# A change to a kernel

A Trainium2 kernel in raw Bass. Each change is traced through the code before it is run; then its result is given, and at the end why.

## The inputs

The reference program's inputs, by name, type and shape:

~~~text
x: float32 [6250, 256]
src: int32 [200000]
dst: int32 [200000]
edge_attr_128: float32 [200000, 128]
node_vec1: float32 [6250, 1]
node_vec1_n2: float32 [6250, 1]
L0_gnn_z_in: float32 [512, 256]
L0_gnn_z_out: float32 [512, 256]
L0_gnn_W_cent: float32 [1, 256]
L0_gnn_b_cent: float32 [256]
L0_gnn_W_vor: float32 [1, 256]
L0_gnn_b_vor: float32 [256]
L0_gnn_W_sum: float32 [128, 256]
L0_gnn_b_sum: float32 [256]
L0_ffn_router_w: float32 [8, 256]
L0_ffn_w1: float32 [8, 256, 256]
L0_ffn_b1: float32 [8, 256]
L0_ffn_w2: float32 [8, 256, 256]
L0_ffn_b2: float32 [8, 256]
L1_gnn_Wq: float32 [256, 256]
L1_gnn_bq: float32 [256]
L1_gnn_Wk: float32 [256, 256]
L1_gnn_bk: float32 [256]
L1_gnn_Wv: float32 [256, 256]
L1_gnn_bv: float32 [256]
L1_gnn_Wo: float32 [256, 256]
L1_gnn_bo: float32 [256]
L1_ffn_Wr: float32 [256, 8]
L1_ffn_br: float32 [8]
L1_ffn_W1: float32 [8, 256, 512]
L1_ffn_b1: float32 [8, 512]
L1_ffn_W2: float32 [8, 512, 256]
L1_ffn_b2: float32 [8, 256]
L1_ffn_gamma: float32 [256]
L1_ffn_beta: float32 [256]
~~~

## The kernel

This version passes the check below. Parts that the changes do not touch are left out, as marked.

~~~python
from contextlib import ExitStack
import concourse.bass as bass
from concourse import mybir
F32 = mybir.dt.float32
BF16 = mybir.dt.bfloat16
I32 = mybir.dt.int32
U32 = mybir.dt.uint32
ALU = mybir.AluOpType
ACT = mybir.ActivationFunctionType
AX = mybir.AxisListType
P = 128
N = 6250
E = 200000
D = 256
# ... lines 15 to 18 left out
NC = NB // CB
CN = CB * P
HEADS = 8
HD = D // HEADS
HW = HD + 1
KW = D + HEADS * HW
SW = HEADS * HW + HEADS
BIG = 1.0e30
NE = 8
# ... lines 28 to 52 left out
S = 4
L2 = 1712
RP = L2 // S
ROWS = P * RP
RB = 4
SB = RB * S
B2 = RP // RB
RING2 = 3
RINGK = 4
# ... lines 62 to 73 left out
    def then(self, ins):
        self.add(ins)
        self.wait()
# ... lines 77 to 81 left out
def allocate(nc, ctx):
# ... lines 83 to 85 left out
    m.sem = lambda name: ctx.enter_context(nc.semaphore(name))
    m.sort_sems = [m.sem(name) for name in ("sort_steps", "sort_turned", "sort_halves")]
    m.bank = [ctx.enter_context(nc.psum_tensor(f"bank{k}", [P, 512], F32)) for k in range(8)]
    m.iota = sb("iota", [P, P])
    m.pidx = sb("pidx", [P, 1])
    m.ident = sb("ident", [P, P])
# ... lines 92 to 125 left out
    def __init__(self, bufs, bits, places, before=None):
# ... lines 127 to 146 left out
    bank = plan.places
# ... lines 148 to 227 left out
def sort_tensor(pe, m, plan, s_step, s_turn):
    bank, per = plan.places, plan.bw // P
    for j in range(7):
        x = plan.buf(plan.flipped(j))
        pe.wait_ge(s_step, plan.base + plan.flipped(j))
        for b in range(plan.banks):
            for q in range(per * b, per * (b + 1)):
                tr = pe.transpose(bank[b][:, (q % per) * P:(q % per + 1) * P], x[:, q * P:(q + 1) * P], m.ident[:, :])
# ... lines 236 to 238 left out
        for b in plan.order():
            for q in range(per * b, per * (b + 1)):
                tr = pe.transpose(bank[b][:, (q % per) * P:(q % per + 1) * P], x[:, q * P:(q + 1) * P], m.ident[:, :])
            tr.then_inc(s_turn, 1)
def sort_scalar(act, nc, plan, half, s_turn, s_half):
    bank, nb, bw = plan.places, plan.banks, plan.bw
# ... lines 245 to 254 left out
def layout_first(m):
# ... lines 256 to 295 left out
    z.tmp, at = cut(m.big, at, 2, NB)
# ... lines 297 to 341 left out
def sort_edges_by_source(nc, m, t, w, z, f):
# ... lines 343 to 348 left out
    with nc.Block() as block:
        @block.gpsimd
        def _(pool):
# ... lines 352 to 354 left out
            st.add(pool.memset(m.ident[:, :], 0.0))
            st.add(pool.memset(m.ones[:, :], 1.0))
            st.wait()
            pool.affine_select(out=m.ident[:, :], in_=m.ident[:, :], compare_op=ALU.not_equal, fill=1.0,
# ... lines 359 to 433 left out
def tail_groups(dve, v, st, q, last, bank, s_need, s_turned, s_look, done=0):
# ... lines 435 to 438 left out
    st.then(v.scalar_tensor_tensor(out=q.rep, in0=q.same, scalar=0.5, in1=q.cont, op0=ALU.is_lt, op1=ALU.mult))
# ... lines 440 to 449 left out
def attribute_sums(nc, m, t, w, z, f):
    sem, bank = m.sem, m.bank
# ... lines 452 to 467 left out
    with nc.Block() as block:
        @block.gpsimd
        def _(pool):
# ... lines 471 to 491 left out
            for q in z.tails:
                pool.indirect_dma_start(out=q.main, out_offset=None, in_=t["sums"][:, :],
                                        in_offset=bass.IndirectOffsetOnAxis(ap=q.row_i, axis=0)).then_inc(s_main, 16)
            pool.wait_ge(s_fix, NP1)
            for h, q in enumerate(z.tails):
                pool.indirect_dma_start(out=t["sums"][:, :], out_offset=bass.IndirectOffsetOnAxis(ap=q.to_i, axis=0),
# ... lines 498 to 500 left out
        def _(sp):
            sp.dma_start(t["sums"][PLACES:SUMROWS, :].rearrange("(p k) f -> p (k f)", p=43), z.zeros[0:43, 0:3 * FE]).then_inc(s_trash, 16)
# ... lines 503 to 521 left out
        def shadow(dve, v, st):
# ... lines 523 to 571 left out
            st.then(v.tensor_scalar(z.nrow_i[0:64, :], src, float(S - 1), None, ALU.add))
# ... lines 573 to 593 left out
            pad, gap = z.tmp[:, 0, :], z.tmp[:, 1, :]
# ... lines 595 to 606 left out
            st.add(v.scalar_tensor_tensor(out=pad, in0=rows, scalar=float(S), in1=deg, op0=ALU.mult, op1=ALU.subtract))
# ... lines 608 to 636 left out
            st.add(v.tensor_scalar(z.rowi, z.t2[:, 0:L2:S], 18, None, ALU.logical_shift_right))
# ... lines 638 to 659 left out
        def _(dve):
# ... lines 661 to 674 left out
            for b in range(B1):
                r = b % RING1
                dve.wait_ge(s_g[r], 16 * GB * (b // RING1 + 1))
                for k in range(GB):
# ... lines 679 to 681 left out
                    own = sum_of(k)
                    if c in PART_START[1:]:
                        st.then(v.tensor_copy(z.saved[:, PART_START.index(c) - 1], sum_of(GB - 1)))
                    if c in PART_START:
                        scan.then(v.tensor_copy(own, z.rows[:, r, k, :]))
                        continue
                    scan.then(v.scalar_tensor_tensor(out=own, in0=sum_of((k - 1) % GB), scalar=z.goes1[:, c:c + 1],
# ... lines 689 to 700 left out
        def _(pe):
# ... lines 702 to 706 left out
            for u in range(2 * HB):
                r, k = u % RING_OH, u // HB
                pe.wait_ge(s_oh, u + 1)
                for j in range(GB):
                    part = sum(u * GB + j >= cut for cut in EDGE_CUT[1:NP1]) if k == 0 else 0
                    mm = pe.matmul(bank[4 + k][:, part * 64:part * 64 + 64], lhsT=z.onehots[r].lo[:, :, j], rhs=z.onehots[r].hi[:, :, j], start=False,
                                   stop=True, skip_group_check=True)
                mm.then_inc(s_ohfree, 1)
            pe.wait_ge(s_ohfree, 2 * HB)
            pe.transpose(bank[7][:, 0:64], m.ones[0:64, :], m.ident[0:64, 0:64]).then_inc(s_hist, 1)
            pe.wait_ge(s_pre, 1)
            for k in range(NP1):
                tr = pe.transpose(bank[6][0:64, (1 + k) * P:(2 + k) * P], z.turned[:, k], m.ident[:, :])
# ... lines 720 to 724 left out
            for k, x in enumerate((*(z.cum[0:64, i] for i in range(NP1 + 1)), z.nrow[0:64, :])):
                tr = pe.transpose(bank[7][:, k * 64:(k + 1) * 64], x, m.ident[0:64, 0:64])
            tr.then_inc(s_turn5, 1)
            sort_tensor(pe, m, plan, s_step, s_turn)
            for h, q in enumerate(z.tails):
                pe.wait_ge(s_need, h + 1)
                pe.transpose(bank[6][:, 0:P], q.eq, m.ident[:, :]).then_inc(s_turned, 1)
# ... lines 732 to 734 left out
            for h, q in enumerate(z.tails):
                mm = pe.matmul(bank[7][:, h * P:(h + 1) * P], lhsT=q.eq, rhs=ends[h], start=True, stop=True, skip_group_check=True)
            mm.then_inc(s_prod, 1)
        @block.scalar
        def _(act):
            into = [t["sums"][P * at:P * (at + n), :].rearrange("(p k) f -> p k f", p=P) for at, n in zip(PART_START, PART_COLS)]
# ... lines 741 to 825 left out
def node_stage(nc, m, t, w, f):
# ... lines 827 to 837 left out
    kvo, at = cut(m.big, at, CB, KW)
# ... lines 839 to 872 left out
    with nc.Block() as block:
        @block.sync
        def _(sp):
# ... lines 876 to 888 left out
            for c in range(NC):
# ... lines 890 to 894 left out
                put(sp.dma_start(t["kv"][c * CN:(c + 1) * CN, :].rearrange("(b p) d -> p b d", p=P), kvo), s["kv_stored"])
# ... lines 896 to 900 left out
        def _(pool):
            def gather(c):
                for h in range(NP1):
                    for b in range(CB):
                        col = slice(c * CB + b, c * CB + b + 1)
                        pool.indirect_dma_start(out=sg[:, h, b, :], out_offset=None, in_=t["sums"][:, :],
# ... lines 907 to 930 left out
        def _(dve):
            v = nc.vector
            pre = Steps(dve, s["node_setup_steps"])
            pre.add(v.memset(kvo[:, :, D:KW].rearrange("p b (h w) -> p b h w", w=HW)[:, :, :, HD], 1.0))
# ... lines 935 to 1018 left out
            def combine(c):
                own = comb[:, c % 2]
# ... lines 1021 to 1024 left out
                st.add(v.tensor_tensor(own, m.iota[:, None, 0:NE].to_broadcast([P, CB, NE]),
# ... lines 1026 to 1028 left out
                st.add(v.tensor_tensor(own, own, wts[:, 2].unsqueeze(2).to_broadcast([P, CB, NE]), ALU.mult))
                st.then(v.tensor_tensor(comb2, comb2, wts[:, 1].unsqueeze(2).to_broadcast([P, CB, NE]), ALU.mult))
                v.tensor_tensor(own, own, comb2, ALU.add).then_inc(s["combine_ready"], 1)
# ... lines 1032 to 1046 left out
            def project(c, b):
# ... lines 1048 to 1055 left out
                v.tensor_tensor(kvo[:, b, D:KW].rearrange("p (h w) -> p h w", w=HW)[:, :, 0:HD],
# ... lines 1057 to 1126 left out
        def _(pe):
# ... lines 1128 to 1138 left out
            def turn(x, j):
                bank = for_scalar()
                for k in range(2):
                    for b in pairs(j):
                        tr = pe.transpose(bank[:, (2 * k + b % 2) * P:(2 * k + b % 2 + 1) * P], x[:, b, k * P:(k + 1) * P], m.ident[:, :])
# ... lines 1144 to 1154 left out
            def turn_sums(c):
                pe.wait_ge(s["sums_masked"], c + 1)
                for lo in (0, 4):
                    bank = for_scalar()
                    for b in range(lo, min(lo + 4, CB)):
                        tr = pe.transpose(bank[:, (b - lo) * P:(b - lo + 1) * P], sg[:, 0, b, :], m.ident[:, :])
                    tr.then_inc(s_af, 1)
                return to_act.n
            def project_sums(turned):
                pe.wait_ge(s_ar, turned)
                for j in range(4):
                    bank = for_vector()
                    for b in pairs(j):
                        mm = pe.matmul(bank[:, (b % 2) * D:(b % 2 + 1) * D], lhsT=sgT[:, b * P:(b + 1) * P], rhs=wsum,
                                       start=True, stop=True)
                    mm.then_inc(s_vf, 1)
            def logits(c, turned):
                pe.wait_ge(s_ar, turned)
                bank = for_vector()
                for b in range(CB):
                    for k in range(2):
                        mm = pe.matmul(bank[:, b * NE:(b + 1) * NE], lhsT=tT[:, c % 2, k, b * P:(b + 1) * P], rhs=router[:, k, :],
                                       start=(k == 0), stop=(k == 1))
                mm.then_inc(s_vf, 1)
            def turn_combine(c):
                pe.wait_ge(s["combine_ready"], c + 1)
                for lo in (0, 4):
                    bank = for_scalar()
                    for b in range(lo, min(lo + 4, CB)):
                        tr = pe.transpose(bank[0:NE, (b - lo) * P:(b - lo + 1) * P], comb[:, c % 2, b, :], m.ident[:, :])
                    tr.then_inc(s_af, 1)
                return to_act.n
            def biases(combined):
                pe.wait_ge(s_ar, combined)
                for j in range(4):
                    bank = for_vector()
                    for b in pairs(j):
                        mm = pe.matmul(bank[:, (b % 2) * D:(b % 2 + 1) * D], lhsT=combT[0:NE, b * P:(b + 1) * P], rhs=b2[0:NE, :],
                                       start=True, stop=True)
                    mm.then_inc(s_vf, 1)
            def hidden(c, e):
                for f in range(2):
                    for h in range(2):
                        bank = for_scalar()
                        for k in range(2):
                            mm = pe.matmul(bank[:, 0:CN // 2], lhsT=w1[:, k, e, f * P:(f + 1) * P],
                                           rhs=tT[:, c % 2, k, h * CN // 2:(h + 1) * CN // 2], start=(k == 0), stop=(k == 1))
                        mm.then_inc(s_af, 1)
                return to_act.n
            def expert(c, e, ready):
                pe.wait_ge(s_ar, ready)
                for j in range(4):
                    bank = for_vector()
                    for b in pairs(j):
                        for k in range(2):
                            mm = pe.matmul(bank[:, (b % 2) * D:(b % 2 + 1) * D], lhsT=hT[:, e % 2, k, b * P:(b + 1) * P],
                                           rhs=w2[:, k, e, :], start=(k == 0), stop=(k == 1))
                    mm.then_inc(s_vf, 1)
            def project(c, b):
                bank = for_vector()
                for k in range(2):
                    mm = pe.matmul(bank[:, 0:D], lhsT=tTb[:, k, b * P:(b + 1) * P], rhs=wqkv[:, k, 0, :], start=(k == 0), stop=(k == 1))
                mm.then_inc(s_vf, 1)
                bank = for_vector()
                for k in range(2):
                    mm = pe.matmul(bank[:, 0:2 * D], lhsT=tTb[:, k, b * P:(b + 1) * P],
                                   rhs=wqkv[:, k, 1:3, :].rearrange("p a d -> p (a d)"), start=(k == 0), stop=(k == 1))
                mm.then_inc(s_vf, 1)
# ... lines 1223 to 1227 left out
            for c in range(NC):
# ... lines 1229 to 1235 left out
                if after:
                    sums = turn_sums(c + 1)
# ... lines 1238 to 1241 left out
                if after:
                    project_sums(sums)
# ... lines 1244 to 1313 left out
                        a(hT[:, e % 2, f, h * CN // 2:(h + 1) * CN // 2], filled()[:, 0:CN // 2],
                          ACT.Gelu, bias=b1[:, 2 * e + f:2 * e + f + 1]).then_inc(s_ar, 1)
            act.wait_ge(s["node_setup_steps"], 2)
            act.wait_ge(f.loaded, LOADS)
            deviation(0, 0)
            copy_sums()
            sigmoids(0)
            deviation(1, 0)
            copy_turned(tT[:, 0], range(4))
            gelu(0)
            gap(0)
            copy_combine()
            for c in range(NC):
                before, after = c > 0, c + 1 < NC
                gelu(1)
                if before:
                    deviation(2, c - 1)
                if after:
                    deviation(0, c + 1)
                gelu(2)
                if before:
                    copy_turned(tTb, (0, 1))
                if after:
                    copy_sums()
                gelu(3)
                if before:
                    copy_turned(tTb, (2, 3))
                gelu(4)
                if after:
                    sigmoids(c + 1)
                gelu(5)
                if after:
                    deviation(1, c + 1)
                gelu(6)
                if after:
                    copy_turned(tT[:, (c + 1) % 2], range(4))
                gelu(7)
                if after:
                    gap(c + 1)
                if after:
                    gelu(0)
                    copy_combine()
            deviation(2, NC - 1)
            copy_turned(tTb, range(4))
def attention(nc, m, t):
    sem, bank = m.sem, m.bank
    kv, at = cut(m.big, 0, RINGK, SB, KW)
    qr, at = cut(m.big, at, RING2, RB, D)
    state, at = cut(m.big, at, RING2, RB, SW)
    peak, at = cut(m.big, at, 2, HEADS, RB + 1)
    fresh, at = cut(m.big, at, HEADS, RB + 1)
    settled, at = cut(m.big, at, 2, HEADS, RB + 1)
    breaks, at = cut(m.big, at, B2, HEADS, RB + 1, dt=BF16)
    links, at = cut(m.big, at, B2, HEADS, RB + 1, dt=BF16)
    score, at = cut(m.big, at, 2, SB, HEADS)
    drop, at = cut(m.big, at, 2, HEADS)
    alpha, at = cut(m.big, at, 2, HEADS)
    tmp, at = cut(m.big, at, HEADS * HW)
    q0, at = cut(m.big, at, D)
    eqT, at = cut(m.big, at, P)
    contb, at = cut(m.big, at, P)
    gmax, at = cut(m.big, at, HEADS)
    dtail, at = cut(m.big, at, 2, HEADS)
    wtail, at = cut(m.big, at, 2, HEADS)
    q, at = tail_layout(m, at, SW)
    s_g = [sem(f"kv_gathered{r}") for r in range(RINGK)]
    s_q = [sem(f"queries_loaded{r}") for r in range(RING2)]
    s_st = [sem(f"states_stored{r}") for r in range(RING2)]
    s_q0 = sem("first_queries")
    s_qry, s_prod, s_sco, s_max = sem("query_steps"), sem("products_ready"), sem("score_steps"), sem("maxima_steps")
    s_diff, s_prob, s_alpha = sem("differences_ready"), sem("weights_ready"), sem("decays_ready")
    s_peak, s_first, s_decay = sem("maxima_copied"), sem("last_maxima_copied"), sem("states_decayed")
    s_val, s_sum, s_upd, s_tmp = sem("values_ready"), sem("sums_ready"), sem("states_ready"), sem("update_steps")
    s_dve = sem("attention_steps")
    s_need, s_turned, s_look = sem("tail2_nodes_ready"), sem("tail2_nodes_turned"), sem("tail2_look_ready")
    s_found, s_cont, s_cturned = sem("tail2_rows_found"), sem("tail2_runs_ready"), sem("tail2_runs_turned")
    s_mturned, s_td, s_tw = sem("tail2_maxima_turned"), sem("tail2_differences"), sem("tail2_weights")
    s_scaled, s_tprod = sem("tail2_scaled"), sem("tail2_products")
    s_main, s_fix, s_fixed = sem("tail2_rows_loaded"), sem("tail2_rows_ready"), sem("tail2_rows_stored")
    def heads(x):
# ... lines 1394 to 1404 stand in the diff
    with nc.Block() as block:
        @block.gpsimd
        def _(pool):
            pool.indirect_dma_start(out=q0, out_offset=None, in_=t["qlin"][:, :],
                                    in_offset=bass.IndirectOffsetOnAxis(ap=m.q0idx[:, :], axis=0)).then_inc(s_q0, 16)
            for b in range(B2):
                r = b % RINGK
                for k in range(SB):
                    c = b * SB + k
                    if b >= RINGK and k % S == 0:
                        pool.wait_ge(s_sum, (b - RINGK) * RB + k // S + 1)
                    pool.indirect_dma_start(out=kv[:, r, k, :], out_offset=None, in_=t["kv"][:, :],
                                            in_offset=bass.IndirectOffsetOnAxis(ap=m.idx2[:, c:c + 1], axis=0)
                                            ).then_inc(s_g[r], 16)
            pool.wait_ge(s_look, 1)
            pool.indirect_dma_start(out=q.row_i, out_offset=None, in_=t["lastrow"][:, :],
                                    in_offset=bass.IndirectOffsetOnAxis(ap=q.look, axis=0)).then_inc(s_found, 16)
            pool.wait_ge(s_found, 16)
            for r in range(RING2):
                pool.wait_ge(s_st[r], 16 * len(range(r, B2, RING2)))
            pool.indirect_dma_start(out=q.main, out_offset=None, in_=t["st"][:, :],
                                    in_offset=bass.IndirectOffsetOnAxis(ap=q.row_i, axis=0)).then_inc(s_main, 16)
            pool.wait_ge(s_fix, 1)
            pool.indirect_dma_start(out=t["st"][:, :], out_offset=bass.IndirectOffsetOnAxis(ap=q.to_i, axis=0),
                                    in_=q.main, in_offset=None).then_inc(s_fixed, 16)
            pool.wait_ge(s_fixed, 16)
        @block.sync
        def _(sp):
            q_from = t["qrow"][0:ROWS, :].rearrange("(p k) d -> p k d", p=P)
            st_to = t["st"][0:ROWS, :].rearrange("(p k) d -> p k d", p=P)
            def load(b):
                sp.dma_start(qr[:, b % RING2], q_from[:, b * RB:(b + 1) * RB, :]).then_inc(s_q[b % RING2], 16)
            for b in range(RING2):
                load(b)
            for b in range(B2):
                if b + RING2 < B2:
                    sp.wait_ge(s_qry, (b + 1) * RB)
                    load(b + RING2)
                sp.wait_ge(s_upd, b + 1)
                sp.wait_ge(s_peak, b + 1)
                sp.dma_start(st_to[:, b * RB:(b + 1) * RB, :], state[:, b % RING2]).then_inc(s_st[b % RING2], 16)
        @block.vector
        def _(dve):
            v = nc.vector
            st = Steps(dve, s_dve)
            qs, sc, mx, up = Steps(dve, s_qry), Steps(dve, s_sco), Steps(dve, s_max), Steps(dve, s_tmp)
            st.add(v.memset(fresh[:, :, 0], -BIG))
            st.add(v.memset(breaks[:, :, :, 0], -3.0 * BIG))
            st.add(v.memset(links[:, :, :, RB], -3.0 * BIG))
            resets = m.reset[:, :].rearrange("p (b r) -> p b r", r=RB).unsqueeze(2).to_broadcast([P, B2, HEADS, RB])
            st.add(v.tensor_copy(breaks[:, :, :, 1:RB + 1], resets))
            st.add(v.tensor_copy(links[:, :, :, 0:RB], resets))
            st.add(v.memset(state[:, RING2 - 1, RB - 1, :], 0.0))
            st.wait()
            tail_groups(dve, v, st, q, last, bank[0], s_need, s_turned, s_look)
            st.then(v.tensor_scalar(eqT, bank[0][:, 0:P], last[:, 0:1], None, ALU.is_equal))
            v.tensor_copy(contb, q.cont.to_broadcast([P, P])).then_inc(s_cont, 1)
            dve.wait_ge(s_cturned, 1)
            st.then(v.tensor_tensor(eqT, eqT, bank[1][:, 0:P], ALU.mult))
            st.then(v.tensor_scalar(eqT, eqT, 1.0, BIG, ALU.subtract, ALU.mult))
            def update(b):
                r = b % RING2
                dve.wait_ge(s_decay, b + 1)
                for i in range(RB):
                    own = state[:, r, i, 0:HEADS * HW]
                    dve.wait_ge(s_sum, b * RB + i + 1)
# ... lines 1471 to 1480 stand in the diff
                    else:
                        up.then(ins)
            def queries(b):
                r = b % RING2
                dve.wait_ge(s_q[r], 16 * (b // RING2 + 1))
                if b == 0:
                    dve.wait_ge(s_q0, 16)
                    qs.then(v.tensor_copy(query(0, 0), q0))
                for k in range(max(b * RB, 1), (b + 1) * RB):
                    qs.then(v.scalar_tensor_tensor(out=query(k // RB, k % RB), in0=query((k - 1) // RB, (k - 1) % RB),
                                                   scalar=m.goes[:, k:k + 1], in1=qr[:, r, k % RB], op0=ALU.mult, op1=ALU.add))
            queries(0)
            for b in range(B2):
                h = b % 2
                g = b % RINGK
                dve.wait_ge(s_g[g], 16 * SB * (b // RINGK + 1))
                keys = kv[:, g, :, 0:D]
                for i in range(RB):
                    row = keys[:, i * S:(i + 1) * S, :]
                    ins = v.tensor_tensor(row, row, query(b, i).unsqueeze(1).to_broadcast([P, S, D]), ALU.mult)
                ins.then_inc(s_prod, 1)
                dve.wait_ge(s_prod, b + 1)
                own = score[:, h]
                sc.then(v.tensor_reduce(own, keys.rearrange("p c (h d) -> p c h d", d=HD), AX.X, ALU.add))
                sc.then(v.tensor_tensor(own, own, m.padneg[:, b * SB:(b + 1) * SB].unsqueeze(2).to_broadcast([P, SB, HEADS]), ALU.add))
                slots = own.rearrange("p (r j) h -> p r j h", j=S)
                mx.then(v.tensor_reduce(fresh[:, :, 1:RB + 1].rearrange("p h r -> p r h"), slots.rearrange("p r j h -> p r h j"),
                                        AX.X, ALU.max))
                if b:
                    dve.wait_ge(s_first, b)
                mx.then(v.tensor_tensor_scan(peak[:, h].rearrange("p h r -> p (h r)"), breaks[:, b].rearrange("p h r -> p (h r)"),
                                             fresh.rearrange("p h r -> p (h r)"), -BIG, ALU.add, ALU.max))
                mx.then(v.tensor_tensor_scan(settled[:, h].rearrange("p h r -> p (h r)")[:, ::-1],
                                             links[:, b].rearrange("p h r -> p (h r)")[:, ::-1],
                                             peak[:, h].rearrange("p h r -> p (h r)")[:, ::-1], -BIG, ALU.add, ALU.max))
                sc.add(v.tensor_tensor(slots, slots, maxima(b, 1, RB).unsqueeze(2).to_broadcast([P, RB, S, HEADS]), ALU.subtract))
                v.scalar_tensor_tensor(out=drop[:, h], in0=peak[:, h, :, 0], scalar=m.reset[:, b * RB:b * RB + 1],
                                       in1=settled[:, h, :, 1], op0=ALU.add, op1=ALU.subtract).then_inc(s_diff, 1)
                if b + 1 < B2:
                    queries(b + 1)
                dve.wait_ge(s_prob, b + 1)
                for i in range(RB):
                    values = kv[:, g, i * S:(i + 1) * S, D:KW].rearrange("p c (h w) -> p c h w", w=HW)
                    v.tensor_tensor(values, values, prob[:, i * S:(i + 1) * S].unsqueeze(3).to_broadcast([P, S, HEADS, HW]),
                                    ALU.mult).then_inc(s_val, 1)
                if b:
                    update(b - 1)
            update(B2 - 1)
            dve.wait_ge(s_found, 16)
            tail_places(dve, v, st, q, m.trash2[:, :])
            dve.wait_ge(s_mturned, 1)
            for k in range(2):
                st.add(v.tensor_tensor(each[:, 4 * k:4 * k + 4, :], bank[2 + k][:, :].rearrange("p (h n) -> p h n", n=P),
                                       eqT.unsqueeze(1).to_broadcast([P, 4, P]), ALU.add))
            st.wait()
            mine = settled[:, (B2 - 1) % 2, :, RB]
            st.then(v.tensor_reduce(gmax, each, AX.X, ALU.max))
            st.then(v.tensor_tensor(gmax, gmax, mine, ALU.max))
            dve.wait_ge(s_main, 16)
            theirs = q.main[:, HEADS * HW:SW]
            st.then(v.tensor_tensor(gmax, gmax, theirs, ALU.max))
            v.tensor_tensor(dtail[:, 0], mine, gmax, ALU.subtract)
            v.tensor_tensor(dtail[:, 1], theirs, gmax, ALU.subtract).then_inc(s_td, 1)
            dve.wait_ge(s_tw, 1)
            v.tensor_tensor(heads(tmp), heads(end[:, 0:HEADS * HW]), wtail[:, 0].unsqueeze(2).to_broadcast([P, HEADS, HW]),
                            ALU.mult).then_inc(s_scaled, 1)
            own = q.main[:, 0:HEADS * HW]
            st.then(v.tensor_tensor(heads(own), heads(own), wtail[:, 1].unsqueeze(2).to_broadcast([P, HEADS, HW]), ALU.mult))
            dve.wait_ge(s_tprod, 1)
            v.tensor_tensor(own, own, bank[4][:, 0:HEADS * HW], ALU.add).then_inc(s_fix, 1)
        @block.tensor
        def _(pe):
            pe.wait_ge(s_need, 1)
            pe.transpose(bank[0][:, 0:P], q.eq, m.ident[:, :]).then_inc(s_turned, 1)
            pe.wait_ge(s_cont, 1)
# ... lines 1556 to 1568 stand in the diff
            for h in range(HEADS):
                tr = pe.transpose(bank[2 + h // 4][:, (h % 4) * P:(h % 4 + 1) * P],
                                  settled[:, (B2 - 1) % 2, h, RB:RB + 1].to_broadcast([P, P]), m.ident[:, :])
            tr.then_inc(s_mturned, 1)
            pe.wait_ge(s_scaled, 1)
            pe.matmul(bank[4][:, 0:HEADS * HW], lhsT=q.eq, rhs=tmp, start=True, stop=True).then_inc(s_tprod, 1)
        @block.scalar
        def _(act):
            a = nc.scalar.activation
            for b in range(B2):
                r, h = b % RING2, b % 2
                act.wait_ge(s_diff, b + 1)
                if b:
                    act.wait_ge(s_val, b * RB)
                a(prob, score[:, h], ACT.Exp).then_inc(s_prob, 1)
                a(alpha[:, h], drop[:, h], ACT.Exp).then_inc(s_alpha, 1)
                if b >= RING2:
                    act.wait_ge(s_st[r], 16 * (b // RING2))
                a(state[:, r, :, HEADS * HW:SW], maxima(b, 1, RB), ACT.Copy).then_inc(s_peak, 1)
                if b + 1 < B2:
                    a(fresh[:, :, 0], settled[:, h, :, RB], ACT.Copy).then_inc(s_first, 1)
                before = state[:, (b - 1) % RING2, RB - 1, :]
                act.wait_ge(s_alpha, b + 1)
                if b:
                    act.wait_ge(s_upd, b)
                else:
                    act.wait_ge(s_need, 1)
                for k in range(HEADS):
                    ins = a(tmp[:, k * HW:(k + 1) * HW], before[:, k * HW:(k + 1) * HW], ACT.Copy, scale=alpha[:, h, k:k + 1])
                ins.then_inc(s_decay, 1)
            act.wait_ge(s_td, 1)
            a(wtail, dtail, ACT.Exp).then_inc(s_tw, 1)
def output_stage(nc, m, t, w, out):
    sem, bank = m.sem, m.bank
    x3, at = cut(m.big, 0, NC, CB, D)
    tT_all, at = cut(m.big, at, NC, 2, CN)
    rows, at = cut(m.big, at, 2, CB, SW)
    att, at = cut(m.big, at, 2, CB, D)
    aT, at = cut(m.big, at, 2, CN)
    tok, at = cut(m.big, at, CB, D)
    wo, at = cut(m.big, at, 2, D)
    bo, at = cut(m.big, at, D)
    bn, at = cut(m.big, at, CB, 6)
    mv, at = cut(m.big, at, NC, CB, 2)
    rstd, at = cut(m.big, at, NC, CB)
    dev, at = cut(m.big, at, CB)
    late_mv, at = cut(m.big, at, CB, 2)
    late_rstd, at = cut(m.big, at, 2, CB)
    den, at = cut(m.big, at, CB, HEADS)
    eps, at = cut(m.big, at, 2)
    sums, at = cut(m.big, at, 2, 2 * NC)
    msum, at = cut(m.big, at, 2)
    wr, at = cut(m.big, at, 2, NE)
    br, at = cut(m.big, at, NE)
    rt, at = cut(m.big, at, 12, NE)
    rti, at = cut(m.big, at, NE, dt=U32)
    names = ("output_weights", "o_setup", "x2_loaded", "attended", "o_steps", "o_norm_stats", "o_norm_deviation", "o_tokens_ready",
             "turned_filled", "turned_read", "projected_filled", "projected_read",
             "route_products", "route_exp", "route_steps", "chosen", "expert_weights",
             "mean_ready", "weights_row", "weights_col", "scaled", "f_hidden", "f_gelu", "f_products",
             "f_steps", "f_norm_stats", "f_norm_deviation", "y_ready", "y_stored", "f_rows")
    s = {n: sem(n) for n in names}
    s_rows = [sem(f"attention_rows_gathered{r}") for r in range(2)]
    s_af, s_ar, s_vf, s_vr = s["turned_filled"], s["turned_read"], s["projected_filled"], s["projected_read"]
    quads = ((0, 4), (4, CB))
    with nc.Block() as block:
        @block.gpsimd
        def _(pool):
            for c in range(NC):
                if c >= 2:
                    pool.wait_ge(s["attended"], c - 1)
                for b in range(CB):
                    col = slice(c * CB + b, c * CB + b + 1)
                    pool.indirect_dma_start(out=rows[:, c % 2, b, :], out_offset=None, in_=t["st"][:, :],
                                            in_offset=bass.IndirectOffsetOnAxis(ap=m.lastrow[:, col], axis=0)
                                            ).then_inc(s_rows[c % 2], 16)
        @block.sync
        def _(sp):
            loads = [(bo, w["L1_gnn_bo"].unsqueeze(0).to_broadcast([P, D])),
                     (wo, w["L1_gnn_Wo"].rearrange("(k p) f -> p k f", p=P)),
# ... lines 1649 to 1657 left out
        def _(dve):
# ... lines 1659 to 1662 left out
            def attended(c):
                own = rows[:, c % 2, :, 0:HEADS * HW].rearrange("p b (h w) -> p b h w", w=HW)
                dve.wait_ge(s_rows[c % 2], (c // 2 + 1) * CB * 16)
                st.then(v.tensor_scalar(den, own[:, :, :, HD], 1e-30, None, ALU.max))
                st.then(v.reciprocal(den, den))
                st.then(v.tensor_tensor(den, den, m.has[:, c * CB:(c + 1) * CB].unsqueeze(2).to_broadcast([P, CB, HEADS]), ALU.mult))
                if c >= 2:
                    dve.wait_ge(s_af, max(8 * (c - 2), 4))
                for b in range(CB):
                    ins = v.tensor_tensor(att[:, c % 2, b, :].rearrange("p (h d) -> p h d", d=HD), own[:, b, :, 0:HD],
                                          den[:, b, :].unsqueeze(2).to_broadcast([P, HEADS, HD]), ALU.mult)
# ... lines 1674 to 1719 left out
            r.then(v.tensor_reduce(msum, sums, AX.X, ALU.add))
# ... lines 1721 to 1749 left out
        def _(act):
# ... lines 1751 to 1760 left out
            def copy_tokens(c):
                for k in range(2):
                    for i, (lo, hi) in enumerate(quads):
# ... lines 1764 to 1767 left out
                        a(tT_all[:, c, k, lo * P:lo * P + n], bk[:, 0:n], ACT.Copy,
                          accum_out=sums[:, k, 2 * c + i:2 * c + i + 1]).then_inc(s_ar, 1)
# ... lines 1770 to 1786 left out
        def _(pe):
            to_act, to_dve = Banks(bank[0:4]), Banks(bank[4:7])
            def turn(x):
                for k in range(2):
                    for lo, hi in quads:
# ... lines 1792 to 1794 left out
                        for b in range(lo, hi):
                            tr = pe.transpose(bk[:, (b - lo) * P:(b - lo + 1) * P], x[:, b, k * P:(k + 1) * P], m.ident[:, :])
# ... lines 1797 to 1804 left out
            def project(turned):
                pe.wait_ge(s_ar, turned)
                for j in range(4):
# ... lines 1808 to 1810 left out
                    for b in range(2 * j, min(2 * j + 2, CB)):
                        for k in range(2):
                            mm = pe.matmul(bk[:, (b % 2) * D:(b % 2 + 1) * D], lhsT=aT[:, k, b * P:(b + 1) * P], rhs=wo[:, k, :],
                                           start=(k == 0), stop=(k == 1))
                    mm.then_inc(s_vf, 1)
# ... lines 1816 to 1825 left out
            for k in range(2):
                mm = pe.matmul(bank[7][0:1, 0:NE], lhsT=msum[:, k:k + 1], rhs=wr[:, k, :], start=(k == 0), stop=(k == 1))
            mm.then_inc(s["route_products"], 1)
# ... lines 1829 to 1838 left out
    with nc.Block() as block:
# ... lines 1840 to 1913 left out
        def _(pe):
            pe.wait_ge(s["weights_row"], 2)
            for e in range(2):
                mm = pe.matmul(bank[7][:, e:e + 1], lhsT=wrow[0:1, e], rhs=m.ones[0:1, 0:1], start=True, stop=True,
                               skip_group_check=True)
            mm.then_inc(s["weights_col"], 1)
            pe.wait_ge(s["expert_weights"], 160)
            for e in range(2):
                mm = pe.matmul(bank[6][:, 0:D], lhsT=wrow[0:1, e], rhs=b2[0:1, e], start=(e == 0), stop=(e == 1))
            mm.then_inc(s["weights_col"], 1)
            pe.wait_ge(s["scaled"], 2)
            def hidden(c, ef):
# ... lines 1926 to 1928 left out
                for h in range(2):
                    for k in range(2):
                        mm = pe.matmul(bank[2 * (ef % 2) + h][:, 0:CN // 2], lhsT=w1[:, e, k, f * P:(f + 1) * P],
                                       rhs=tT_all[:, c, k, h * CN // 2:(h + 1) * CN // 2],
                                       start=(k == 0), stop=(k == 1))
                mm.then_inc(s["f_hidden"], 1)
            def products(c, ef):
                pe.wait_ge(s["f_gelu"], c * 8 + ef + 1)
                for b in range(CB):
                    mm = pe.matmul(bank[4 + b // 2][:, (b % 2) * D:(b % 2 + 1) * D], lhsT=hT[:, ef % 2, b * P:(b + 1) * P],
                                   rhs=w2[:, ef // 4, ef % 4, :], start=(ef == 0 and b % 2 == 0), stop=(ef == 7), skip_group_check=True)
                mm.then_inc(s["f_rows"], 1)
                return mm
            def chunk(c, first=False):
# ... lines 1943 to 1950 left out
                pe.transpose(bank[0][0:P, 0:P], m.ident[:, :], m.ident[:, :]).then_inc(s["f_products"], 1)
            for c in range(NC):
                chunk(c, first=(c == 0))
def build_program(nc, w, out):
    def dram(name, shape, dt=F32):
        return nc.dram_tensor(name, shape, dt, kind="Internal").ap()
    t = {
        "keys1": dram("keys_by_source", [sum(P << bits for bits in PART_BITS)], I32),
        "keys2": dram("keys_by_source_and_destination", [KEYS], I32),
        "sums": dram("running_sums", [SUMROWS, FE]),
# ... lines 1961 to 1965 left out
        "kv": dram("keys_values", [NB * P, KW]),
# ... lines 1967 to 1995 left out
~~~

## The check

Each version is built for the chip and then run in the instruction-level simulator with its race detector on. The run must end, and the outputs must be finite and agree with the reference within bounds. A version can fail by a data race, a semaphore race, a deadlock, NaN or inf, wrong values, a read of memory that it has not written, or a refusal by the build. The simulator fills memory that was never written with NaN and refuses most reads of bytes that still belong to an earlier tile. The race detector takes semaphore waits and drains, with what follows from them, as order. Queue order serves between TensorE's matmuls and transposes, except in the row-tile case below; on another engine it does not order a compute instruction's write after an earlier compute instruction's read, whatever the distance. It also counts as data races, when nothing orders them, two engines on one PSUM bank and 32-partition quadrant, reads included; two matmuls from different row tiles of one tiling mode into one bank and quadrant; and two Pool instructions in which different Q7 cores both read or both write the same 16 partitions, the cores being counted from each operand's start partition. A wait on an engine's compute instruction covers its earlier compute instructions. Most reads of SBUF or PSUM bytes last written under another tensor's name are refused, padding included.

## Change 1, to the kernel above

~~~diff
--- before.py
+++ after.py
@@ -1394,11 +1394,12 @@
         return x.rearrange("p (h w) -> p h w", w=HW)
     def maxima(b, first, count):
         return settled[:, b % 2, :, first:first + count].rearrange("p h r -> p r h")
-    def weighted(i):
-        return bank[i][:, 0:HEADS * HW]
-    prob = bank[7][:, 0:SB * HEADS].rearrange("p (c h) -> p c h", h=HEADS)
+    sums = (bank[0], bank[1], bank[2], bank[3], bank[6], bank[7])
+    def weighted(b, i):
+        return sums[(b * RB + i) % len(sums)][:, 0:HEADS * HW]
+    prob = bank[7][:, 512 - SB * HEADS:512].rearrange("p (c h) -> p c h", h=HEADS)
     def query(b, i):
-        return bank[4 + (2 * b + i // 2) % 3][:, (i % 2) * D:(i % 2 + 1) * D]
+        return bank[4 + i // 2][:, (i % 2) * D:(i % 2 + 1) * D]
     each = qr.rearrange("p a r d -> p (a r d)")[:, 0:HEADS * P].rearrange("p (h n) -> p h n", n=P)
     last = m.last2[:, :]
     end = state[:, (B2 - 1) % RING2, RB - 1, :]
@@ -1471,10 +1472,10 @@
                     if i == 0:
                         if b >= RING2:
                             dve.wait_ge(s_st[r], 16 * (b // RING2))
-                        up.then(v.tensor_tensor(own, tmp, weighted(i), ALU.add))
+                        up.then(v.tensor_tensor(own, tmp, weighted(b, i), ALU.add))
                         continue
                     ins = v.scalar_tensor_tensor(out=own, in0=state[:, r, i - 1, 0:HEADS * HW], scalar=m.goes[:, b * RB + i:b * RB + i + 1],
-                                                 in1=weighted(i), op0=ALU.mult, op1=ALU.add)
+                                                 in1=weighted(b, i), op0=ALU.mult, op1=ALU.add)
                     if i == RB - 1:
                         ins.then_inc(s_upd, 1)
                         dve.wait_ge(s_upd, b + 1)
@@ -1556,13 +1557,15 @@
             pe.transpose(bank[1][:, 0:P], contb, m.ident[:, :]).then_inc(s_cturned, 1)
             for b in range(B2):
                 for i in range(RB):
-                    if b and i < RB - 1:
-                        pe.wait_ge(s_tmp, (RB - 1) * (b - 1) + i + 1)
-                    elif b:
-                        pe.wait_ge(s_upd, b)
+                    if b * RB + i >= len(sums):
+                        past, row = divmod(b * RB + i - len(sums), RB)
+                        if row < RB - 1:
+                            pe.wait_ge(s_tmp, (RB - 1) * past + row + 1)
+                        else:
+                            pe.wait_ge(s_upd, past + 1)
                     pe.wait_ge(s_val, b * RB + i + 1)
                     for j in range(S):
-                        mm = pe.matmul(weighted(i), lhsT=m.ident[:, :], rhs=kv[:, b % RINGK, i * S + j, D:KW],
+                        mm = pe.matmul(weighted(b, i), lhsT=m.ident[:, :], rhs=kv[:, b % RINGK, i * S + j, D:KW],
                                        start=(j == 0), stop=(j == S - 1), skip_group_check=True)
                     mm.then_inc(s_sum, 1)
             pe.wait_ge(s_upd, B2)
~~~

### Trace

1. The diff, hunk by hunk.
 - Helpers: `weighted(b, i)` now picks one of six banks (0, 1, 2, 3, 6, 7) by `(b * RB + i) % 6`, columns 0:264. `prob` moves inside bank 7 from columns 0:128 to 384:512. `query` goes from three rotating banks (4, 5, 6) to banks 4 and 5.
 - `update(b)`: two call sites take the new index; they read PSUM.
 - TensorE loop: the reuse wait becomes a distance of six rows on `s_tmp` or `s_upd`, and the matmul output is `weighted(b, i)`.

2. Sizes. `HEADS * HW` is 8 × 33 = 264 fp32 columns. `SB * HEADS` is 16 × 8 = 128, so `prob` covers 384:512. In bank 7 the sums end at column 264, so no bytes overlap, and every output stays in one bank of 512. The query halves are 256 columns each, so four rows fill banks 4 and 5 exactly.

3. Query banks. Does `queries(b + 1)` overwrite rows of batch b that are still being read? The products of batch b read `query(b, i)`. They end in `ins.then_inc(s_prod, 1)`, and DVE runs `dve.wait_ge(s_prod, b + 1)` before it reaches `queries(b + 1)`; a wait on an engine's compute instruction covers its earlier compute instructions. Inside the chain, row 4(b+1) reads `query(b, 3)` (bank 5, upper half) and writes bank 4, lower half. Bank 5's upper half is rewritten three steps later, and each step is a `qs.then`, which waits. Each instruction has one PSUM tensor input, `in0`, with `in1` in SBUF, which is legal. `query(0, 0)` is filled from `q0` by `qs.then` before the chain reads it. Banks 4 and 5 have no other user until the tail's `bank[4]` matmul, which waits for `s_scaled`. The two-bank form closes.

4. Reuse waits, by hand, with n = b·4 + i. For n = 0 to 5 there is no wait, and six distinct banks are used. Banks 0 and 1 were used by the tail preparation, whose reads come in program order before the DVE instructions that feed `s_val`, with waits in `st.then`. At n = 6 (b=1, i=2) the divmod gives past=0, row=0, so `s_tmp >= 1`: update(0) has consumed row 0 from bank 0. At n = 9, past=0 and row=3, so `s_upd >= 1`. At n = 427, n − 6 = 421 gives past=105, row=1, so `s_tmp >= 317`. `up.then` fires three times per batch, so row 1 of batch 105 is number 105·3 + 2 = 317. The counts agree.

5. Can these waits form a cycle? Row n = 6 needs update(0), which DVE issues after the values of batch 1. Update(0) needs `s_decay >= 1` and `s_sum` up to 4, and rows 0 to 3 need only `s_val`. In the middle, n = 200 (b=50, i=0) waits for n = 194 (batch 48, row 2), which update(48) consumes after the values of batch 49, before batch 50's values are issued. Pool's `s_sum` waits lag by four batches. No cycle appears.

6. Bank 7 now has two kinds of user. Which rows land there? n % 6 == 5 gives n = 5 (b=1, i=1), n = 11 (b=2, i=3), n = 17 (b=4, i=1), n = 23 (b=5, i=3), and so on. In the same bank ScalarE writes `a(prob, score[:, h], ACT.Exp)`, and DVE reads `prob` in the four value multiplies. All of them span 128 partitions, so every quadrant is shared. The Trainium skill's PSUM page says two different engines on one bank and quadrant collide even at disjoint columns, so the move to columns 384:512 gives no separation.

7. Is the matmul of n = 5 ordered against DVE's reads of `prob` in batch 1? DVE issues, for i = 0 to 3, `v.tensor_tensor(values, values, prob[...], ALU.mult).then_inc(s_val, 1)`, with no wait inside the loop. TensorE's gate is `pe.wait_ge(s_val, b * RB + i + 1)`, here 6, reached when multiply i = 1 of batch 1 completes. No reuse wait applies at n = 5. DVE's multiplies i = 2 and i = 3, raising `s_val` to 7 and 8, still read `prob` in bank 7. Nothing makes them wait for this matmul: the next DVE wait on `s_sum` that reaches 6 is in update(1), in iteration 2. Nothing makes the matmul wait for 8 either. The pair is unordered in both directions, and in time the matmul starts just as those reads run.

8. Does n = 11 escape, being the last row of its batch? Its gate is `s_val >= 12`, so DVE's batch 2 reads are finished. ScalarE's Exp for batch 3 waits for `s_diff >= 4` and `act.wait_ge(s_val, 12)`, neither of which implies `s_sum >= 12`. DVE sends the fourth `s_diff` after update(1), which needs only `s_sum` up to 8. The matmul n = 11 and the Exp write of batch 3 are therefore unordered in bank 7 as well. A further suspicion is update(1)'s read of n = 5 against the Exp of batch 3; that one closes, because `s_diff` 4 follows update(1) on DVE, where the `s_upd` wait completes it.

9. Remaining places. Bank 6 has the sums alone during the loop. The tail transposes into banks 2 and 3 follow `pe.wait_ge(s_upd, B2)`, so all 428 sums have been read. `weighted` is the only PSUM input of each update instruction; `tmp` and `state` lie in SBUF. `start=(j == 0)` clears bits in its own bank only; `prob` is ScalarE data that no matmul accumulates on.

10. Weighing. Counts, reuse distances and values are sound, and the query change closes. The fault is bank 7: from n = 5 on, TensorE writes there while DVE is still free to read `prob`, and at n = 11 ScalarE may write `prob` at the same time. The missing order holds on every schedule and is met in batch 1, before any output is compared. The forecast is a PSUM bank conflict reported as a data race.

Verdict before the run: it fails with a data race (chance of passing: 3 in 100).

### Result

The version failed with a data race.

~~~text
PsumBankConflict: PSUM bank conflict (core 0): PE WRITE(bank7) and the earlier DVE READ(bank7) both use PSUM bank 7, partitions 0-31, and nothing orders them: the earlier instruction is DVE instruction #5766 and engine PE is only synchronized with DVE instructions through #5764.
Prior Instruction I-31416 : DVE TensorTensor out=[dt.float32@big_set+14816:[[47232, 128], [520, 4], [1, 264]]] in=[dt.float32@big_set+14816:[[47232, 128], [520, 4], [1, 264]], dt.float32@bank7_set+480:[[512, 128], [1, 32], [0, 33]]] op=AluOpType.mult  update:S[values_ready]++1
Current Instruction I-36430 :  PE Matmult wait:S[values_ready]>=6 out=[dt.float32@bank7_set:[[512, 128], [1, 264]]] in=[dt.float32@big_set+10656:[[47232, 128], [1, 264]], dt.float32@ident_set:[[128, 128], [1, 128]]] start_tensor_calc=True stop_tensor_calc=False tile_size=(128, 128) tile_position=(0, 0) 
~~~

## Trying a fix

Step 7 found this: PE's `wait:S[values_ready]>=6` is row n = 5, and `bank7_set+480` is 384 + 12 × 8, the `prob` read of multiply i = 3. Removing `bank[7]` from `sums` also cures step 8's race; eight banks cannot hold six sums, two queries and `prob`.

~~~diff
--- before.py
+++ after.py
@@ -1395,5 +1395,5 @@
     def maxima(b, first, count):
         return settled[:, b % 2, :, first:first + count].rearrange("p h r -> p r h")
-    sums = (bank[0], bank[1], bank[2], bank[3], bank[6], bank[7])
+    sums = (bank[0], bank[1], bank[2], bank[3], bank[6])
     def weighted(b, i):
         return sums[(b * RB + i) % len(sums)][:, 0:HEADS * HW]
~~~

Bank 7 then holds `prob` alone, under its old waits, and TensorE never writes it here. `len(sums)` carries the new distance of five into both users: n = 5 waits for `s_tmp >= 1`, n = 8 for `s_upd >= 1`, n = 427 for `s_tmp >= 318`. Each awaited row belongs to an update that needs only earlier sums, so no cycle arises. The remaining risk is a fault hidden behind the first, perhaps in the two query banks; it looks small. Chance of passing: 93 in 100.

The patched version passed the check.

The run confirms that no race is left in the simulator with `prob` alone in bank 7; the patched version was not run on a chip. The patch cures the fault without a wait between TensorE and the users of `prob`. It gives up the sixth sum bank, so reuse comes at a distance of five rows, one more than before the change. The move of `prob` to 384:512 stays but no longer serves a purpose. Eight banks cannot give six sums, two queries and `prob` a bank each; keeping the sixth sum in bank 7 beside `prob` would have needed further order, for instance waits on TensorE for the batch's remaining `prob` reads and on ScalarE for the sums before the next Exp, and this was not tried.

## Why change 1 failed

The deciding rule is the check's and that of the PSUM page in the Trainium skill: two engines on one bank and quadrant conflict even at disjoint columns. Before the change, the sums kept to banks 0 to 3 and the queries to banks 4 to 6, so TensorE did not write `prob`'s bank in this loop.

A chip can be harmed too (not run): the matmul becomes free to start while DVE reads remain, and that page reports error 1004 and mostly wrong data for colliding reads.

The trace in hindsight. The forecast before the first run was right, and steps 6 and 7 decided it. Recounted: 428 rows, n = 427 giving 421 = 105·4 + 1 and `s_tmp` 317, and `s_sum` up to 8 for update(1).

Step 8's second conflict, the n = 11 matmul against the Exp of batch 3, follows from the printed waits, but no run shows it; the patched version does not have it, since no sum lies in bank 7. The patched version keeps the two-bank `query` of step 3, and the divmod form of step 4's waits at a distance of five rows instead of six, so both of these hold in the simulator; the counts at distance six rest on the trace alone.

To carry over. When a rotation of PSUM banks is widened onto a bank that another engine still uses, treat the whole bank and quadrant as one resource: moving the other tensor to free columns gives no separation, so look for an order against each of the other engines' accesses to it, earlier and later, not just the row at hand.
